# A change to a kernel

A Trainium2 kernel in raw Bass. Each change is traced through the code before it is run; then its result is given, and at the end why.

## The inputs

From the reference program:

~~~python
kernel_name = 'mk_hybrid_d1_jaxref_r8_f259c6'
~~~

The reference program's inputs, by name, type and shape:

~~~text
L0_attn_a_x: float32 [16, 256, 128]
L0_attn_a_head_dim_mask: int32 [128]
L0_attn_a_w_q: float32 [128, 128]
L0_attn_a_w_k: float32 [128, 128]
L0_attn_a_w_v: float32 [128, 128]
L0_attn_a_w_o: float32 [128, 128]
L0_attn_b_attn_W: float32 [128, 384]
L0_attn_b_attn_b: float32 [384]
L0_attn_b_out_W: float32 [128, 128]
L0_attn_b_out_b: float32 [128]
L0_ffn_router_w: float32 [128, 8]
L0_ffn_w1: float32 [8, 128, 512]
L0_ffn_b1: float32 [8, 512]
L0_ffn_w2: float32 [8, 512, 128]
L0_ffn_b2: float32 [8, 128]
L0_ffn_sw1: float32 [128, 512]
L0_ffn_sb1: float32 [512]
L0_ffn_sw2: float32 [512, 128]
L0_ffn_sb2: float32 [128]
~~~

## The kernel

This version passes the check below. Parts that the changes do not touch are left out, as marked.

~~~python
import math
from contextlib import ExitStack
import concourse.bass as bass
from concourse import mybir
ALU = mybir.AluOpType
ACT = mybir.ActivationFunctionType
AX = mybir.AxisListType
F32 = mybir.dt.float32
BF16 = mybir.dt.bfloat16
F32R = mybir.dt.float32r
I32 = mybir.dt.int32
U32 = mybir.dt.uint32
P = 128
SEQS, SEQ, D = 16, 256, 128
T = SEQS * SEQ
NT = T // P
PAIRS = SEQS // 2
E, F = 8, 512
FT = F // P
CAP = min(max(4, math.ceil(2 * 1.25 * T / E)), T)
CH = 2
CHUNKS = CAP // P // CH
NCH = E * CHUNKS
PIECES = T // (CH * P)
FRONT = (10, 10)
ITEMS = PIECES + NCH
SLOT_TILES = E * CHUNKS * CH
RING = 5
ROWS = 10
XR = 136
BLK = 32
# ... lines 32 to 38 stand in the diff
QUERY_EXP, KEY_EXP = 52, -61
SHARED_SCALE = 0.1
HEADS, HD = 16, 8
GRP = HEADS // 4
LAYERS = 2
# ... lines 44 to 50 stand in the diff
    if value > 0:
        eng.wait_ge(sem, value)
# ... lines 53 to 56 left out
def item_of_chunk(l, c):
    return ITEMS * l + FRONT[l] + c
def item_of_piece(l, p):
    return ITEMS * l + (p if p < FRONT[l] else p + NCH)
def valid(pair):
    return 0 <= pair < PAIRS
# ... lines 63 to 67 left out
def build(nc, x_in, hd_mask, w_q, w_k, w_v, w_o, attn_W, attn_b, out_W, out_b, router_w,
          w1, b1, w2, b2, sw1, sb1, sw2, sb2, out):
    with ExitStack() as ctx:
        def sb(name, shape, dt=F32):
            return ctx.enter_context(nc.sbuf_tensor(name, shape, dt))
# ... lines 73 to 79 stand in the diff
        ident = sb("ident", [P, P])
        before = sb("before", [P, P], BF16)
        ones_bf = sb("ones_bf", [P, P], BF16)
        rev = sb("rev", [P, E])
        neg_half = sb("neg_half", [P, 4])
# ... lines 85 to 90 stand in the diff
        wo_m = sb("wo_m", [P, D])
        m_qk = sb("m_qk", [P, D])
# ... lines 93 to 96 left out
        b2_b = sb("b2_b", [P, E, D]); sb2_b = sb("sb2_b", [P, D])
        x = sb("x", [P, NT, D])
        xnT_all = sb("xnT_all", [P, T])
        xr = sb("xr", [P, NT, XR])
# ... lines 101 to 103 left out
        xn = sb("xn", [P, 4, D])
# ... lines 105 to 120 stand in the diff
            yo = shared_place.enter_context(nc.sbuf_tensor("yo", [P, RING, CH, D], F32))
        xg = xg_all[:, 0:RING * CH * D].rearrange("p (r i e) -> p r i e", r=RING, e=BLK)
        x_id = xg_all[:, RING * CH * D:].rearrange("p (r j k) -> p r j k", r=RING, j=CH)
# ... lines 124 to 131 left out
        oT = sb("oT", [P, GRP, SEQ])
# ... lines 133 to 137 left out
        hT = sb("hT", [P, 2, FT, CH * P])
# ... lines 139 to 144 stand in the diff
        qkv_w = sb("qkv_w", [P, HEADS, 3, HD]); w3 = sb("w3", [P, 3, HEADS, HD]); ow = sb("ow", [P, D])
        bv_b = sb("bv_b", [P, HEADS, HD]); ob_b = sb("ob_b", [P, D]); bq_s = sb("bq_s", [P, 1])
        S = Signals()
        S.const_pool = sem("const_pool")
        S.const_dve = sem("const_dve")
        S.x_head = sem("x_head")
        S.x_second = sem("x_second")
        S.x_tail = sem("x_tail")
        S.w_in = sem("w_in")
        S.wqkv_in = sem("wqkv_in")
        S.w_moe_in = sem("w_moe_in")
        S.bias_in = sem("bias_in")
        S.bias_tr = sem("bias_tr")
        S.bias_set = sem("bias_set")
        S.w_tr = sem("w_tr")
        S.w_trs = sem("w_trs")
        S.wfold_mm = sem("wfold_mm")
        S.wfold = sem("wfold")
        S.zero_set = sem("zero_set")
        S.slots_zeroed = sem("slots_zeroed")
        S.rows_zeroed = sem("rows_zeroed")
        S.bdk_zeroed = sem("bdk_zeroed")
        S.key_mask = sem("key_mask")
        S.key_mask_in = sem("key_mask_in")
        S.query_mask = sem("query_mask")
        S.query_mask_out = sem("query_mask_out")
        S.ln_stats = sem("ln_stats")
        S.ln_mv = sem("ln_mv")
        S.ln_ve = sem("ln_ve")
        S.ln_rstd = sem("ln_rstd")
        S.xn_ready = sem("xn_ready")
        S.xn_tr = sem("xn_tr")
        S.xnT_ready = sem("xnT_ready")
        S.gv_done = sem("gv_done")
        S.gT_ready = sem("gT_ready")
        S.v_ready = sem("v_ready")
        S.scores_done = sem("scores_done")
        S.max_ready = sem("max_ready")
        S.probs_ready = sem("probs_ready")
        S.probs_tr = sem("probs_tr")
        S.pT_ready = sem("pT_ready")
        S.y_done = sem("y_done")
        S.rsum_ready = sem("rsum_ready")
        S.attn_added = sem("attn_added")
        S.ln2_stats = sem("ln2_stats")
        S.ln2_mv = sem("ln2_mv")
        S.ln2_ve = sem("ln2_ve")
        S.ln2_rstd = sem("ln2_rstd")
        S.ln_nb = sem("ln_nb")
        S.ln2_nb = sem("ln2_nb")
        S.ln_nm = sem("ln_nm")
        S.ln2_nm = sem("ln2_nm")
        S.xn2_ready = sem("xn2_ready")
        S.xn2_tr = sem("xn2_tr")
        S.xn2T_ready = sem("xn2T_ready")
        S.logits_done = sem("logits_done")
        S.lead = sem("lead")
        S.exped = sem("exped")
        S.second = sem("second")
        S.counts_done = sem("counts_done")
        S.placed = sem("placed")
        S.limits = sem("limits")
        S.gated = sem("gated")
        S.slots1 = sem("slots1")
# ... lines 209 to 215 stand in the diff
        S.sw1_split = sem("sw1_split")
        S.w1_split = sem("w1_split")
        S.bias_added = sem("bias_added")
        S.h_done = sem("h_done")
        S.h_ready = sem("h_ready")
        S.yo_done = sem("yo_done")
        S.yo_ready = sem("yo_ready")
        S.w1_in0 = sem("w1_in0")
# ... lines 224 to 235 stand in the diff
        S.init_b = sem("init_b")
        S.tb_done = sem("tb_done")
        S.tb_ready = sem("tb_ready")
        S.qk_done = sem("qk_done")
        S.qk32_ready = sem("qk32_ready")
        S.vb_done = sem("vb_done")
        S.vb_ready = sem("vb_ready")
        S.hilo_hi = sem("hilo_hi")
        S.hilo_done = sem("hilo_done")
        S.qks_stored0 = sem("qks_stored0")
        S.qks_stored1 = sem("qks_stored1")
        S.bdk_in0 = sem("bdk_in0")
        S.bdk_in1 = sem("bdk_in1")
        S.qc_in0 = sem("qc_in0")
        S.qc_in1 = sem("qc_in1")
        S.a_done = sem("a_done")
        S.amax_done = sem("amax_done")
        S.negT_done = sem("negT_done")
        S.neg_set = sem("neg_set")
        S.c_done = sem("c_done")
        S.exp_done = sem("exp_done")
        S.aff_done = sem("aff_done")
        S.pv_done = sem("pv_done")
        S.ot_ready = sem("ot_ready")
        S.otr_done = sem("otr_done")
        S.osum_ready = sem("osum_ready")
        S.on_ready = sem("on_ready")
        S.onT_done = sem("onT_done")
        S.onT_ready = sem("onT_ready")
        S.pr_done = sem("pr_done")
        S.xb_added = sem("xb_added")
        S.ob_added = sem("ob_added")
        S.v_set = sem("v_set")
        gat = [sem(f"loaded{k}") for k in range(RING)]
        sca = [sem(f"scattered{k}") for k in range(RING)]
        y_back = [sem(f"y_back{k}") for k in range(PAIRS)]
# ... lines 272 to 286 stand in the diff
            if w < 4:
                return bank[(4, 6)[w % 2]]
# ... lines 289 to 292 left out
        def _(sp):
# ... lines 294 to 299 left out
            zeros = xg_all[:, :]
# ... lines 301 to 314 left out
            def weights(ge):
                h, e = ge % 2, ge % E
                sm = (S.w1_in0, S.w1_in1)[h]
                if ge >= 2:
                    l, last = (ge - 2) // E, CHUNKS * ((ge - 2) % E) + CHUNKS - 1
                    sp.wait_ge(S.yo_done, item_of_chunk(l, last) + 1)
                    sp.wait_ge(S.w1_split, ge - 1)
                sp.dma_start(w1_s[h][:, :], w1[e:e + 1, :, :].rearrange("a p f -> p (a f)")).then_inc(sm, 16)
                sp.dma_start(w2_s[h][:, :, :], w2[e:e + 1, :, :].rearrange("a (f p) d -> p (a f) d", p=P)).then_inc(sm, 16)
# ... lines 324 to 330 stand in the diff
                    sp.dma_start(xg[BLK * b:BLK * b + BLK, g % RING, :, :], by_block[:, :, BLK * b:BLK * b + BLK]).then_inc(gat[g % RING], 16)
                sp.dma_start(x_id[:, g % RING, :, :], rows[:, D:XR].rearrange("(j p) k -> p j k", j=CH)).then_inc(gat[g % RING], 16)
            def chunk_loads(l):
# ... lines 334 to 338 left out
                for c in range(NCH):
                    if c + RING < NCH:
                        load(l, c + RING)
                    if c % CHUNKS == 1 and CHUNKS < c < NCH - CHUNKS:
                        weights(E * l + c // CHUNKS + 1)
# ... lines 344 to 354 stand in the diff
                sp.wait_ge(S.hilo_done, n + 1)
# ... lines 356 to 359 left out
                sp.dma_start(qc[96:P, par, :, :].bitcast(F32).rearrange("p g (a q) -> p (g a) q", a=2), mask_rows.unsqueeze(1).broadcast_to([32, 2 * GRP, P])).then_inc(q_in, 16)
                sp.wait_ge(rows_stored, 16 * t + 16)
                rows = qk_rows[par].rearrange("(g r) a b t -> r g a b t", g=GRP)
# ... lines 363 to 371 left out
                for part, half in enumerate((0, 0, 1)):
# ... lines 373 to 389 stand in the diff
            for par in range(2):
                sp.dma_start(bdk[96:P, par, 1 - par:GRP, :, :].bitcast(F32).rearrange("p g j t -> p g (j t)"),
                             src.broadcast_to([32, GRP - 1 + par, 4 * SEQ])).then_inc(S.key_mask_in, 16)
            sp.wait_ge(S.query_mask, SPAN + 1)
# ... lines 394 to 397 left out
            weights(E)
# ... lines 399 to 422 stand in the diff
                return ins.then_inc(S.const_pool, 1)
            const(pool.memset(ident[:, :], 0.0))
# ... lines 425 to 428 left out
            const(pool.affine_select(out=ident[:, :], in_=ident[:, :], compare_op=ALU.not_equal, fill=1.0,
                                     base=0, pattern=[[-1, P]], channel_multiplier=1))
            const(pool.affine_select(out=before[:, :], in_=before[:, :], compare_op=ALU.is_gt, fill=0.0,
                                     base=0, pattern=[[1, P]], channel_multiplier=-1))
# ... lines 433 to 436 left out
            const(pool.iota(base_row[0:1, 0:E], [[-CAP, E]], base=-CAP, channel_multiplier=0, allow_small_or_imprecise_dtypes=True))
            const(pool.iota(base_row[0:1, E:2 * E], [[CAP, E]], base=0, channel_multiplier=0, allow_small_or_imprecise_dtypes=True))
# ... lines 439 to 444 stand in the diff
            assert n_const == N_CONST_POOL, n_const
            def key_masks():
                rows = bdk[96:P, 0, 0, 0, 0:P]
                pool.memset(rows.bitcast(F32), -2.0 ** (KEY_EXP + STEP * SPAN)).then_inc(S.key_mask, 1)
                for m in range(SPAN, 0, -1):
                    pool.wait_ge(S.key_mask, SPAN - m + 1)
                    pool.affine_select(out=rows, in_=rows, compare_op=ALU.is_ge, pattern=[[1, P]], channel_multiplier=-SPAN,
                                       base=4 * SPAN - m, fill=-2.0 ** (KEY_EXP + STEP * (m - 1)) if m > 1 else 0.0).then_inc(S.key_mask, 1)
                pool.wait_ge(S.key_mask, SPAN + 1)
                pool.affine_select(out=rows, in_=rows, compare_op=ALU.is_ge, pattern=[[0, P]], channel_multiplier=1,
                                   base=-4, fill=0.0).then_inc(S.key_mask, 1)
# ... lines 456 to 465 left out
            def query_masks():
                rows = qc[96:P, 0, 0, 0:P]
                pool.memset(rows.bitcast(F32), 0.0).then_inc(S.query_mask, 1)
                for l in range(SPAN):
                    pool.wait_ge(S.query_mask, l + 1)
                    pool.affine_select(out=rows, in_=rows, compare_op=ALU.not_equal, pattern=[[1, P]], channel_multiplier=-SPAN,
                                       base=4 * SPAN - l, fill=2.0 ** (QUERY_EXP - STEP * l)).then_inc(S.query_mask, 1)
# ... lines 473 to 498 left out
            def dispatch(l, k):
# ... lines 500 to 506 left out
                if k == 0:
                    if l == 0:
                        pool.wait_ge(S.slots_zeroed, 16)
                    else:
                        pool.wait_ge(S.xg_used, NCH)
                pool.indirect_dma_start(x_slots, bass.IndirectOffsetOnAxis(ap=slot_u[:, c, t:t + 1], axis=0),
                                        xr[:, t, :], None, bounds_check=last_slot, oob_is_err=False
                                        ).then_inc(S.slots1 if c else slots2[n % 2], 16)
# ... lines 515 to 529 stand in the diff
                pool.wait_ge(S.const_pool, N_CONST_POOL)
# ... lines 531 to 632 left out
        def _(pe):
# ... lines 634 to 861 left out
            def values(t, par, g):
                n = 2 * t + par
                U = GRP * n + g
                pe.wait_ge(S.aff_done, U + 1)
                if g == 0:
                    pe.wait_ge(S.v_set, n + 1)
                if g == 0:
                    need(pe, S.ot_ready, n)
                c0 = (g // 2) * SEQ
                for kt in range(2):
                    for j in range(4):
                        if kt == 0:
                            rhs = pt[:, g % 2, j // 2, (j % 2) * SEQ:(j % 2) * SEQ + SEQ]
                        else:
                            rhs = pt[:, g % 2, 2, j * P:j * P + P]
                        m = pe.matmul(OB[32 * j:32 * j + 32, c0 + kt * P:c0 + SEQ], v_ext[:, par, kt, 4 * g + j, :], rhs,
                                      start=(kt == 0 and g % 2 == 0), stop=(kt == 1 and g % 2 == 1))
                m.then_inc(S.pv_done, 1)
# ... lines 880 to 1014 left out
            pe.wait_ge(S.yo_ready, ITEMS - 2)
            pe.wait_ge(S.init_b, 1)
            for i in range(-1, PAIRS):
                attn_b_pair(i)
# ... lines 1019 to 1036 stand in the diff
                act.dma_start(dst[:, :], src).then_inc(S.wqkv_in, 16)
            act.dma_start(wo[:, :], w_o).then_inc(S.w_in, 16)
# ... lines 1039 to 1123 left out
            def first_chunk(l):
# ... lines 1125 to 1132 left out
                for b in range(BY_SP_FIRST, D // BLK):
                    act.dma_start(xg[BLK * b:BLK * b + BLK, g % RING, :, :], by_block[:, :, BLK * b:BLK * b + BLK]).then_inc(gat[g % RING], 16)
            def moe(l, start, upto):
                last = PAIRS * (l + 1) - 1
                for w in range(start, upto):
# ... lines 1138 to 1140 left out
                    if l == 0 and w == 0:
# ... lines 1142 to 1163 stand in the diff
                n = 2 * t + par
                act.wait_ge(S.pv_done, GRP * (n + 1))
                need(act, S.otr_done, n)
                act.activation(oT[:, 0:2, :].rearrange("p g t -> p (g t)"), OB[:, :], ACT.Copy).then_inc(S.ot_ready, 1)
# ... lines 1168 to 1172 left out
            def first_rows():
                rows = qk_rows[0].rearrange("(g r) a b t -> r g a b t", g=GRP)
# ... lines 1175 to 1284 left out
        def _(dve):
# ... lines 1286 to 1327 left out
            def over_e(a):
                return a.unsqueeze(2).broadcast_to([P, 4, E])
# ... lines 1330 to 1348 left out
            def second(n, k):
                q, done = n % PAIRS, SECOND * n + k
                mk = MK[:, 4 * q:4 * q + 4, :]
                if k == 0:
                    dve.wait_ge(S.exped, n + 1)
                    dve.wait_ge(S.lead, LEAD * (n + 1))
                    dve.scalar_tensor_tensor(out=t2[:, :, :], in0=mk[:, :, E:2 * E], scalar=0.5, in1=G[:, 4 * q:4 * q + 4, :],
                                             op0=ALU.is_lt, op1=ALU.mult).then_inc(S.second, 1)
# ... lines 1357 to 1365 stand in the diff
                    dve.tensor_reduce(r4[:, :], t3[:, :, :], AX.X, ALU.max).then_inc(S.second, 1)
                elif k == 5:
                    dve.tensor_tensor(mk[:, :, 0:E], t3[:, :, :], over_e(r4[:, :]), ALU.is_equal).then_inc(S.second, 1)
                elif k == 6:
                    dve.tensor_reduce(cnt[:, :], mk.rearrange("p t e -> p e t"), AX.X, ALU.add).then_inc(S.second, 1)
# ... lines 1371 to 1396 left out
            def limits(l, k):
                done = LIMITS * l + k
                slots = lambda a: a[:, :].rearrange("p (e s) -> p e s", e=E)
                over_s = lambda a: a[:, :].unsqueeze(2).broadcast_to([P, E, SLOT_TILES // E])
                if k == 0:
                    dve.wait_ge(S.counts_done, PAIRS * (l + 1))
                    dve.scalar_tensor_tensor(out=lim1[:, :], in0=bank[5][:, 384 + E:384 + 2 * E], scalar=float(CAP), in1=first_slot[:, :],
                                             op0=ALU.min, op1=ALU.add).then_inc(S.limits, 1)
                elif k == 1:
                    dve.scalar_tensor_tensor(out=lim2[:, :], in0=bank[5][:, 384:384 + E], scalar=-1.0, in1=end_slot[:, :],
                                             op0=ALU.mult, op1=ALU.add).then_inc(S.limits, 1)
                elif k == 2:
# ... lines 1409 to 1463 stand in the diff
                dve.wait_ge(S.scores_done, n + 1)
                dve.tensor_reduce(negmax[:, par, :], SC_[par][:, :].rearrange("p (q k) -> p q k", q=2), AX.X, ALU.max,
                                  negate=True).then_inc(S.max_ready, 1)
            def inverse_sums(n):
                dve.wait_ge(S.probs_ready, n + 1)
                dve.reciprocal(rsum[:, n % 2, :], psums[:, n % 2, :]).then_inc(S.rsum_ready, 1)
            def add_attn(n):
                dve.wait_ge(S.y_done, n + 1)
                dve.wait_ge(S.rsum_ready, n + 1)
                for q in range(2):
                    xs = x[:, 2 * n + q, :]
# ... lines 1475 to 1578 left out
            def bias_add(l, q):
                xs = x[:, 4 * q:4 * q + 4, :]
# ... lines 1581 to 1592 left out
            def rows_of(l, c):
                g = NCH * l + c
                dve.wait_ge(gat[g % RING], 16 * CHUNK_LOADS * (g // RING + 1))
# ... lines 1596 to 1609 stand in the diff
                    return
# ... lines 1611 to 1619 stand in the diff
                    c = w - FRONT[l]
# ... lines 1621 to 1634 left out
                    elif l == 0 and w == 2:
                        for k in range(SECOND):
                            second(last, k)
                    elif l == 0 and w == 3:
# ... lines 1639 to 1663 stand in the diff
                        for k in range(LIMITS):
                            limits(l, k)
# ... lines 1666 to 1670 left out
                        gates(l, c - 5)
# ... lines 1672 to 1707 stand in the diff
                if k == 0:
# ... lines 1709 to 1753 left out
            def attn_b_pair(i):
                for h in range(2):
                    for g in range(GRP):
# ... lines 1757 to 1784 left out
                        if again and g == 3:
                            placed(PAIRS + i - 3, 3, MB)
# ... lines 1787 to 1794 stand in the diff
                            stats_b(i + 2)
# ... lines 1796 to 1856 left out
            for i in range(-1, PAIRS):
# ... lines 1858 to 1868 stand in the diff
def kernel(**inputs):
# ... lines 1870 to 1882 left out
~~~

## The check

Each version is built for the chip and then run in the instruction-level simulator with its race detector on. The run must end, and the outputs must be finite and agree with the reference within bounds. A version can fail by a data race, a semaphore race, a deadlock, NaN or inf, wrong values, a read of memory that it has not written, or a refusal by the build. The simulator fills memory that was never written with NaN and refuses most reads of bytes that still belong to an earlier tile. The race detector takes semaphore waits and drains, with what follows from them, as order. Queue order serves between TensorE's matmuls and transposes, except in the row-tile case below; on another engine it does not order a compute instruction's write after an earlier compute instruction's read, whatever the distance. It also counts as data races, when nothing orders them, two engines on one PSUM bank and 32-partition quadrant, reads included; two matmuls from different row tiles of one tiling mode into one bank and quadrant; and two Pool instructions in which different Q7 cores both read or both write the same 16 partitions, the cores being counted from each operand's start partition. A wait on an engine's compute instruction covers its earlier compute instructions. Most reads of SBUF or PSUM bytes last written under another tensor's name are refused, padding included.

## Change 1, to the kernel above

~~~diff
--- before.py
+++ after.py
@@ -32,7 +32,6 @@
 CHUNK_LOADS = D // BLK + 1
 BY_SP_FIRST = 2
 FAR = 65536.0
-OUT = 4.0 * T
 EPS = 1e-5
 TINY = 1.1920928955078125e-07
 STEP, SPAN = 27, 5
@@ -44,7 +43,7 @@
 WB_LOADS = 11
 QUAD = 4 * P
 LEAD, SECOND, PLACED = 5, 8, 5
-LIMITS, GATES = 7, 14
+LIMITS, GATES = 7, 11
 START = 4
 BY_SP = 7
 def need(eng, sem, value):
@@ -73,7 +72,7 @@
         def sem(name):
             return ctx.enter_context(nc.semaphore(name))
         x_slots = nc.dram_tensor("x_slots", [E * CAP, XR], F32).ap()
-        y_rows = nc.dram_tensor("y_rows", [2 * T, D], F32).ap()
+        y_rows = nc.dram_tensor("y_rows", [LAYERS * T + E * CAP, D], F32).ap()
         qk_rows = nc.dram_tensor("qk_rows", [2, P, 2, 2, SEQ], F32).ap()
         mask_rows = nc.dram_tensor("mask_rows", [32, P], F32).ap()
         bank = [ctx.enter_context(nc.psum_tensor(f"bank{k}", [P, 512], F32)) for k in range(8)]
@@ -85,6 +84,7 @@
         base_row = sb("base_row", [P, 32], BF16)
         first_slot = sb("first_slot", [P, E]); end_slot = sb("end_slot", [P, E])
         slot_id = sb("slot_id", [P, SLOT_TILES])
+        slot_dump = sb("slot_dump", [P, SLOT_TILES])
         wq = sb("wq", [P, D]); wk = sb("wk", [P, D]); wv = sb("wv", [P, D]); wo = sb("wo", [P, D])
         mask_i = sb("mask_i", [P, 1], I32); mask_f = sb("mask_f", [P, 1])
         wT = sb("wT", [P, 3, D])
@@ -105,16 +105,16 @@
         xnT = sb("xnT", [P, 2, SEQ]); v_s = sb("v_s", [P, 2, 2, D])
         negmax = sb("negmax", [P, 2, 2]); psums = sb("psums", [P, 2, 2]); rsum = sb("rsum", [P, 2, 2])
         r1 = sb("r1", [P, 4]); S_ = sb("S_", [P, 4, E]); t1 = sb("t1", [P, 4, E]); r2 = sb("r2", [P, 4])
-        r3 = sb("r3", [P, 4]); t2 = sb("t2", [P, 4, E]); t3 = sb("t3", [P, 4, E]); r4 = sb("r4", [P, 4])
+        t2 = sb("t2", [P, 4, E]); t3 = sb("t3", [P, 4, E]); r4 = sb("r4", [P, 4])
         cnt = sb("cnt", [P, 2 * E]); sel = sb("sel", [P, 4, 2, 2 * E]); far = sb("far", [P, 4, 2])
         G = sb("G", [P, NT, E]); MK = sb("MK", [P, NT, 2 * E], BF16); acc = sb("acc", [P, 2, 2 * E], BF16)
         RR = sb("RR", [P, NT, 4]); slot_u = sb("slot_u", [P, 2, NT], U32)
-        lim1 = sb("lim1", [P, E]); lim2 = sb("lim2", [P, E]); ge1 = sb("ge1", [P, SLOT_TILES]); ge2 = sb("ge2", [P, SLOT_TILES])
+        lim1 = sb("lim1", [P, E]); lim2 = sb("lim2", [P, E]); is_first = sb("is_first", [P, SLOT_TILES]); live = sb("live", [P, SLOT_TILES])
         row_add = sb("row_add", [P, SLOT_TILES])
         zs = sb("zs", [P, NT]); gx = sb("gx", [P, NT, E]); es = sb("es", [P, NT]); den = sb("den", [P, NT])
-        gk = sb("gk", [P, 2, NT]); gate = sb("gate", [P, 2, NT])
+        gk = sb("gk", [P, NT]); gate = sb("gate", [P, NT])
         with ExitStack() as shared_place:
-            y_all = shared_place.enter_context(nc.sbuf_tensor("y_all", [P, 2, NT, D], F32))
+            y_all = shared_place.enter_context(nc.sbuf_tensor("y_all", [P, NT, D], F32))
         bdk = sb("bdk", [P, 2, GRP, 4, SEQ], F32R)
         with ExitStack() as shared_place:
             xg_all = shared_place.enter_context(nc.sbuf_tensor("xg_all", [P, RING * CH * XR], F32))
@@ -139,6 +139,8 @@
         w1_s = [sb(f"w1_s{k}", [P, F]) for k in range(2)]
         w2_s = [sb(f"w2_s{k}", [P, FT, D]) for k in range(2)]
         row_cur = sb("row_cur", [P, ROWS, CH], U32)
+        share = sb("share", [P, ROWS, CH])
+        b2_share = sb("b2_share", [P, 2, CH, D])
         yab = sb("yab", [P, 2, 4, D])
         v_ext = sb("v_ext", [P, 2, 2, HEADS, 32])
         negp = sb("negp", [P, 2, P])
@@ -209,7 +211,6 @@
         S.slots2_even = sem("slots2_even")
         S.slots2_odd = sem("slots2_odd")
         S.xg_used = sem("xg_used")
-        S.row_set = sem("row_set")
         S.xT_hi = sem("xT_hi")
         S.xT_ready = sem("xT_ready")
         S.w1_hi = sem("w1_hi")
@@ -224,12 +225,11 @@
         S.w1_in1 = sem("w1_in1")
         S.y_in0 = sem("y_in0")
         S.y_in1 = sem("y_in1")
-        S.comb = sem("comb")
         S.y_used = sem("y_used")
         S.tail_scaled = sem("tail_scaled")
-        S.diag_set = sem("diag_set")
-        S.tail_mm = sem("tail_mm")
-        S.tail_half_dve = sem("tail_half_dve")
+        S.b2_shared = sem("b2_shared")
+        S.share_set = sem("share_set")
+        S.tail_last = sem("tail_last")
         S.tail_dve = sem("tail_dve")
         S.stored = sem("stored")
         S.wb_in = sem("wb_in")
@@ -272,15 +272,9 @@
         slots2 = (S.slots2_even, S.slots2_odd)
         x_rows = x_in.rearrange("b (h p) d -> p (b h) d", p=P)
         out_rows = out.rearrange("b (h p) d -> p (b h) d", p=P)
-        N_CONST_POOL, KEY_MASK_STEPS = 16, SPAN + 8
+        N_CONST_POOL, KEY_MASK_STEPS = 17, SPAN + 8
         block = ctx.enter_context(nc.Block())
-        TAIL_SCALE = {54: (0, 1, 2), 55: (3, 4, 5)}
-        BY_PE = 6
-        diag_places = (v_ext[:, :, :, :, :].rearrange("p a k (h i) r -> p (a k h) (i r)", i=4),
-                       oT[:, :, :].rearrange("p g (j q) -> p (g j) q", q=P))
-        def diag(k):
-            return diag_places[k // 16][:, k % 16, :]
-        pe_bank = {6: bank[5], 7: bank[4]}
+        BY_ACT = {54: 4, 55: 6}
         def quad_pieces(l, q):
             return max(item_of_piece(l, 2 * q), item_of_piece(l, 2 * q + 1)) + 1
         def yb(w, l):
@@ -324,7 +318,7 @@
             def load(l, c):
                 g = NCH * l + c
                 need(sp, S.xg_used, g - RING + 1)
-                need(sp, S.row_set, g - RING + 1)
+                need(sp, S.share_set, g - RING + 1)
                 rows = x_slots[CH * P * c:CH * P * (c + 1), :]
                 by_block = rows.rearrange("(i r) d -> r i d", r=BLK)
                 for b in range(BY_SP_FIRST if c == 0 else D // BLK):
@@ -344,11 +338,10 @@
             def rows_back(l):
                 for r in range(RING):
                     sp.wait_ge(sca[r], 32 * (NCH // RING) * (l + 1))
-            y_in = (S.y_in0, S.y_in1)
-            def y_load(p, c):
-                need(sp, (S.comb, S.y_used)[c], p)
-                rows = y_rows[c * T + QUAD * p:c * T + QUAD * (p + 1), :].rearrange("(q t) d -> q t d", q=P)
-                sp.dma_start(yab[:, c, :, :], rows).then_inc(y_in[c], 16)
+            def y_load(p):
+                need(sp, S.y_used, p - 1)
+                rows = y_rows[QUAD * p:QUAD * (p + 1), :].rearrange("(q t) d -> q t d", q=P)
+                sp.dma_start(yab[:, p % 2, :, :], rows).then_inc((S.y_in0, S.y_in1)[p % 2], 16)
             def restack(t, par):
                 n = 2 * t + par
                 rows_stored, k_in, q_in = ((S.qks_stored0, S.bdk_in0, S.qc_in0), (S.qks_stored1, S.bdk_in1, S.qc_in1))[par]
@@ -373,17 +366,17 @@
                     sp.dma_start(qc[32 * part:32 * part + 32, par, :, :].bitcast(F32), rows[:, :, half, 0, :]).then_inc(q_in, 16)
             def attn_b_pair(i):
                 for h in range(2):
-                    if valid(i + 3):
-                        y_load(i + 3, h)
+                    if h == 0 and valid(i + 3):
+                        y_load(i + 3)
                     if valid(i + 1):
                         restack(i + 1, h)
             weights(0)
             weights(1)
-            sp.dma_start(y_rows.rearrange("(p a r) d -> p a (r d)", p=P, a=8), zeros[:, 0:8 * D].unsqueeze(1).broadcast_to([P, 8, 8 * D])
+            sp.dma_start(y_rows[0:2 * T].rearrange("(p a r) d -> p a (r d)", p=P, a=8), zeros[:, 0:8 * D].unsqueeze(1).broadcast_to([P, 8, 8 * D])
                          ).then_inc(S.rows_zeroed, 16)
             sp.wait_ge(S.rows_zeroed, 16)
             sp.dma_start(bdk[0:96, :, :, :, :].bitcast(F32).rearrange("p a g j t -> p (a g j t)"),
-                         y_rows.rearrange("(p r) d -> p (r d)", p=P)[0:96]).then_inc(S.bdk_zeroed, 16)
+                         y_rows[0:2 * T].rearrange("(p r) d -> p (r d)", p=P)[0:96]).then_inc(S.bdk_zeroed, 16)
             sp.wait_ge(S.bdk_zeroed, 16)
             sp.wait_ge(S.key_mask, KEY_MASK_STEPS)
             src = bdk[96:P, 0, 0, :, :].bitcast(F32).rearrange("p j t -> p (j t)").unsqueeze(1)
@@ -399,24 +392,25 @@
             weights(E + 1)
             rows_back(0)
             for p in range(2):
-                for c in range(2):
-                    y_load(p, c)
+                y_load(p)
             for i in range(-1, PAIRS + 1):
                 attn_b_pair(i)
             chunk_loads(1)
             rows_back(1)
             for q in range(PAIRS):
-                for c in range(2):
-                    rows = y_rows[c * T + QUAD * q:c * T + QUAD * (q + 1), :].rearrange("(p t) d -> p t d", p=P)
-                    sp.dma_start(y_all[:, c, 4 * q:4 * q + 4, :], rows).then_inc(y_back[q], 16)
+                rows = y_rows[T + QUAD * q:T + QUAD * (q + 1), :].rearrange("(p t) d -> p t d", p=P)
+                sp.dma_start(y_all[:, 4 * q:4 * q + 4, :], rows).then_inc(y_back[q], 16)
             for q in range(PAIRS):
-                sp.wait_ge(S.tail_dve, q + 1)
+                if q < PAIRS - 1:
+                    sp.wait_ge(S.tail_dve, q + 1)
+                else:
+                    sp.wait_ge(S.yo_ready, ITEMS * LAYERS)
                 sp.dma_start(out_rows[:, 4 * q:4 * q + 4, :], x[:, 4 * q:4 * q + 4, :]).then_inc(S.stored, 16)
             sp.wait_ge(S.stored, 16 * PAIRS)
         @block.gpsimd
         def _(pool):
             n_const = 0
-            last_slot, last_row = pool.to_reg(E * CAP - 1), pool.to_reg(2 * T - 1)
+            last_slot, last_row = pool.to_reg(E * CAP - 1), pool.to_reg(LAYERS * T + E * CAP - 1)
             def const(ins):
                 nonlocal n_const
                 n_const += 1
@@ -439,6 +433,7 @@
             const(pool.iota(first_slot[:, :], [[CAP, E]], base=0, channel_multiplier=0, allow_small_or_imprecise_dtypes=True))
             const(pool.iota(end_slot[:, :], [[CAP, E]], base=CAP, channel_multiplier=0, allow_small_or_imprecise_dtypes=True))
             const(pool.iota(slot_id[:, :], [[CH * P, NCH], [P, CH]], base=0, channel_multiplier=1, allow_small_or_imprecise_dtypes=True))
+            const(pool.iota(slot_dump[:, :], [[CH * P, NCH], [P, CH]], base=LAYERS * T, channel_multiplier=1, allow_small_or_imprecise_dtypes=True))
             const(pool.iota(xr[:, :, D].rearrange("p (q j) -> p q j", j=4), [[QUAD, PAIRS], [1, 4]], base=0, channel_multiplier=4,
                             allow_small_or_imprecise_dtypes=True))
             const(pool.memset(xr[:, :, D + 1:XR], 0.0))
@@ -515,15 +510,15 @@
             def scatter(l, c):
                 g = NCH * l + c
                 pool.wait_ge(S.yo_ready, item_of_chunk(l, c) + 1)
-                pool.wait_ge(S.row_set, g + 1)
-                if c == 0:
-                    if l == 0:
-                        pool.wait_ge(S.bdk_zeroed, 16)
-                    else:
-                        pool.wait_ge(S.y_used, PAIRS)
+                pool.wait_ge(S.share_set, g + 1)
+                if g == 0:
+                    pool.wait_ge(S.bdk_zeroed, 16)
+                if g > 0 and c % CHUNKS == 0:
+                    for r in range(RING):
+                        pool.wait_ge(sca[r], 32 * (g // RING))
                 for j in range(CH):
                     pool.indirect_dma_start(y_rows, bass.IndirectOffsetOnAxis(ap=row_cur[:, g % ROWS, j:j + 1], axis=0),
-                                            yo[:, g % RING, j, :], None, bounds_check=last_row, oob_is_err=False
+                                            yo[:, g % RING, j, :], None, bounds_check=last_row, oob_is_err=True, compute_op=ALU.add
                                             ).then_inc(sca[g % RING], 16)
             def attn_a():
                 rstd_of(0, 1)
@@ -1019,18 +1014,6 @@
             attn_b_end()
             moe(1, START, ITEMS)
             second_mm(1, ITEMS - 1)
-            pe.wait_ge(S.diag_set, 16)
-            pe.wait_ge(S.limits, LIMITS * LAYERS)
-            pe.wait_ge(S.xT_ready, ITEMS * LAYERS)
-            pe.wait_ge(S.h_ready, ITEMS * LAYERS - 1)
-            for q in range(BY_PE, PAIRS):
-                pe.wait_ge(y_back[q], 32)
-                for j in range(4):
-                    k = 8 * (q - BY_PE) + 2 * j
-                    out_ = pe_bank[q][:, j * P:(j + 1) * P]
-                    pe.matmul(out_, diag(k), y_all[:, 0, 4 * q + j, :], start=True, stop=False)
-                    m = pe.matmul(out_, diag(k + 1), y_all[:, 1, 4 * q + j, :], start=False, stop=True)
-                m.then_inc(S.tail_mm, 1)
         @block.scalar
         def _(act):
             for dst, src in ((wq, w_q), (wk, w_k), (wv, w_v)):
@@ -1142,22 +1125,25 @@
                         r_copy(last)
                     elif l == 0 and w == 1:
                         gate_exps(last)
-                    c = w - FRONT[l] - 24
-                    if l == 1 and 0 <= c < 8:
-                        for k in range(2 * c, 2 * c + 2):
-                            diagonal(k)
-                    if l == 1 and w in TAIL_SCALE:
-                        for q in TAIL_SCALE[w]:
-                            scale_tail(q)
-            def diagonal(k):
-                t = 4 * BY_PE + k // 2
-                act.wait_ge(S.gated, GATES * LAYERS)
-                act.activation(diag(k), ident[:, :], ACT.Copy, scale=gate[:, k % 2, t:t + 1]).then_inc(S.diag_set, 1)
+                    if 0 <= w - FRONT[l] < NCH:
+                        b2_scaled(l, w - FRONT[l])
+                    if l == 1 and w in BY_ACT:
+                        scale_tail(BY_ACT[w])
+            def b2_scaled(l, c):
+                g = NCH * l + c
+                act.wait_ge(S.share_set, g + 1)
+                if c >= 2:
+                    act.wait_ge(S.yo_ready, item_of_chunk(l, c - 2) + 1)
+                elif l > 0:
+                    act.wait_ge(S.yo_ready, item_of_chunk(l - 1, NCH - 2 + c) + 1)
+                for j in range(CH):
+                    a = act.activation(b2_share[:, c % 2, j, :], b2_b[:, c // CHUNKS, :], ACT.Copy, scale=share[:, g % ROWS, j:j + 1])
+                a.then_inc(S.b2_shared, 1)
             def scale_tail(q):
-                act.wait_ge(y_back[q], 32)
+                act.wait_ge(y_back[q], 16)
                 act.wait_ge(S.gated, GATES * LAYERS)
                 for t in range(4 * q, 4 * q + 4):
-                    a = act.activation(y_all[:, 1, t, :], y_all[:, 1, t, :], ACT.Copy, scale=gate[:, 1, t:t + 1])
+                    a = act.activation(y_all[:, t, :], y_all[:, t, :], ACT.Copy, scale=gate[:, t:t + 1])
                 a.then_inc(S.tail_scaled, 1)
             AB, CB, OB, MB, XB, ZB = bank[0:2], bank[2:4], bank[4], bank[5], bank[6], bank[7]
             def o_copy(t, par):
@@ -1357,9 +1343,9 @@
                     return
                 dve.wait_ge(S.second, done)
                 if k == 1:
-                    dve.tensor_reduce(r3[:, :], t2[:, :, :], AX.X, ALU.max).then_inc(S.second, 1)
+                    dve.tensor_reduce(xr[:, 4 * q:4 * q + 4, D + 1], t2[:, :, :], AX.X, ALU.max).then_inc(S.second, 1)
                 elif k == 2:
-                    dve.tensor_tensor(t3[:, :, :], t2[:, :, :], over_e(r3[:, :]), ALU.is_equal).then_inc(S.second, 1)
+                    dve.tensor_tensor(t3[:, :, :], t2[:, :, :], over_e(xr[:, 4 * q:4 * q + 4, D + 1]), ALU.is_equal).then_inc(S.second, 1)
                 elif k == 3:
                     dve.tensor_tensor(t3[:, :, :], t3[:, :, :], rev_b, ALU.mult).then_inc(S.second, 1)
                 elif k == 4:
@@ -1409,55 +1395,48 @@
                     dve.wait_ge(S.limits, done)
                     dve.tensor_tensor(lim2[:, :], lim2[:, :], lim1[:, :], ALU.max).then_inc(S.limits, 1)
                 elif k == 3:
-                    dve.tensor_tensor(slots(ge1), slots(slot_id), over_s(lim1), ALU.is_ge).then_inc(S.limits, 1)
+                    if l == 1:
+                        dve.wait_ge(S.share_set, NCH)
+                    dve.tensor_tensor(slots(is_first), slots(slot_id), over_s(lim1), ALU.is_lt).then_inc(S.limits, 1)
                 elif k == 4:
                     dve.wait_ge(S.limits, done)
-                    dve.tensor_tensor(slots(ge2), slots(slot_id), over_s(lim2), ALU.is_ge).then_inc(S.limits, 1)
+                    dve.tensor_tensor(slots(live), slots(slot_id), over_s(lim2), ALU.is_ge).then_inc(S.limits, 1)
                 elif k == 5:
                     dve.wait_ge(S.limits, done)
-                    dve.tensor_scalar(ge2[:, :], ge2[:, :], -OUT, None, ALU.mult).then_inc(S.limits, 1)
+                    dve.tensor_tensor(live[:, :], live[:, :], is_first[:, :], ALU.add).then_inc(S.limits, 1)
                 else:
                     dve.wait_ge(S.limits, done)
                     if l == 1:
-                        dve.wait_ge(S.row_set, NCH)
-                    dve.scalar_tensor_tensor(out=row_add[:, :], in0=ge1[:, :], scalar=T + OUT, in1=ge2[:, :],
-                                             op0=ALU.mult, op1=ALU.add).then_inc(S.limits, 1)
+                        dve.wait_ge(S.share_set, NCH)
+                    dve.scalar_tensor_tensor(out=row_add[:, :], in0=live[:, :], scalar=0.5, in1=slot_dump[:, :],
+                                             op0=ALU.is_lt, op1=ALU.mult).then_inc(S.limits, 1)
             def gates(l, k):
                 done = GATES * l + k
                 if k > 0:
                     dve.wait_ge(S.gated, done)
-                m2, m1 = MK[:, :, 0:E], MK[:, :, E:2 * E]
-                lim = lim1[:, :].unsqueeze(1).broadcast_to([P, NT, E])
                 if k == 0:
                     a = dve.tensor_reduce(zs[:, :], G[:, :, :], AX.X, ALU.add)
                 elif k == 1:
-                    dve.reciprocal(zs[:, :], zs[:, :])
-                    a = dve.tensor_tensor(gx[:, :, :], G[:, :, :], m1, ALU.mult)
+                    lim = lim1[:, :].unsqueeze(1).broadcast_to([P, NT, E])
+                    a = dve.tensor_tensor(gx[:, :, :], MK[:, :, 0:E], lim, ALU.mult)
                 elif k == 2:
-                    a = dve.tensor_reduce(gk[:, 0, :], gx[:, :, :], AX.X, ALU.add)
+                    a = dve.tensor_reduce(es[:, :], gx[:, :, :], AX.X, ALU.add)
                 elif k == 3:
-                    a = dve.tensor_tensor(gx[:, :, :], G[:, :, :], m2, ALU.mult)
+                    a = dve.scalar_tensor_tensor(out=es[:, :], in0=RR[:, :, 0], scalar=-1.0, in1=es[:, :], op0=ALU.mult, op1=ALU.is_ge)
                 elif k == 4:
-                    a = dve.tensor_reduce(gk[:, 1, :], gx[:, :, :], AX.X, ALU.add)
+                    a = dve.tensor_tensor(gk[:, :], xr[:, :, D + 1], es[:, :], ALU.mult)
                 elif k == 5:
-                    a = dve.tensor_tensor(gx[:, :, :], m2, lim, ALU.mult)
+                    a = dve.scalar_tensor_tensor(out=den[:, :], in0=RR[:, :, 3], scalar=float(CAP), in1=gk[:, :], op0=ALU.is_lt, op1=ALU.add)
                 elif k == 6:
-                    a = dve.tensor_reduce(es[:, :], gx[:, :, :], AX.X, ALU.add)
+                    a = dve.reciprocal(zs[:, :], zs[:, :])
                 elif k == 7:
-                    dve.scalar_tensor_tensor(out=gk[:, 0, :], in0=RR[:, :, 3], scalar=float(CAP), in1=gk[:, 0, :], op0=ALU.is_lt, op1=ALU.mult)
-                    a = dve.scalar_tensor_tensor(out=es[:, :], in0=RR[:, :, 0], scalar=-1.0, in1=es[:, :], op0=ALU.mult, op1=ALU.is_ge)
+                    a = dve.tensor_tensor(den[:, :], den[:, :], zs[:, :], ALU.mult)
                 elif k == 8:
-                    a = dve.tensor_tensor(gk[:, 1, :], gk[:, 1, :], es[:, :], ALU.mult)
+                    a = dve.tensor_scalar(den[:, :], den[:, :], TINY, None, ALU.max)
                 elif k == 9:
-                    a = dve.tensor_tensor(gk[:, :, :], gk[:, :, :], zs[:, :].unsqueeze(1).broadcast_to([P, 2, NT]), ALU.mult)
-                elif k == 10:
-                    a = dve.tensor_tensor(den[:, :], gk[:, 0, :], gk[:, 1, :], ALU.add)
-                elif k == 11:
-                    a = dve.tensor_scalar(den[:, :], den[:, :], TINY, None, ALU.max)
-                elif k == 12:
                     a = dve.reciprocal(den[:, :], den[:, :])
                 else:
-                    a = dve.tensor_tensor(gate[:, :, :], gk[:, :, :], den[:, :].unsqueeze(1).broadcast_to([P, 2, NT]), ALU.mult)
+                    a = dve.tensor_tensor(gate[:, :], zs[:, :], den[:, :], ALU.mult)
                 a.then_inc(S.gated, 1)
             def maxes(n):
                 par = n % 2
@@ -1596,14 +1575,19 @@
                 if c == 0:
                     dve.wait_ge(S.limits, LIMITS * (l + 1))
                 need(dve, sca[g % RING], 32 * ((g - ROWS) // RING + 1))
-                dve.tensor_tensor(row_cur[:, g % ROWS, :], x_id[:, g % RING, :, 0], row_add[:, CH * c:CH * c + CH], ALU.add
-                                  ).then_inc(S.row_set, 1)
+                dve.scalar_tensor_tensor(out=row_cur[:, g % ROWS, :], in0=x_id[:, g % RING, :, 0], scalar=float(l * T),
+                                         in1=row_add[:, CH * c:CH * c + CH], op0=ALU.add, op1=ALU.max)
+                need(dve, S.yo_ready, item_of_chunk(*divmod(g - ROWS, NCH)) + 1 if g >= ROWS else 0)
+                dve.tensor_tensor(share[:, g % ROWS, :], x_id[:, g % RING, :, 1], is_first[:, CH * c:CH * c + CH], ALU.max
+                                  ).then_inc(S.share_set, 1)
             def y_copy(l, w):
                 n, p = ITEMS * l + w, piece_of(l, w)
                 rows = yb(w, l)[:, 0:CH * P].rearrange("p (a d) -> p a d", a=CH)
                 dve.wait_ge(S.yo_done, n + 1)
                 if p is not None:
                     dve.wait_ge(S.bias_added, PAIRS * l + p // 2 + 1)
+                    if l == 1 and p // 2 == PAIRS - 1:
+                        dve.wait_ge(S.tail_last, 1)
                     xs = x[:, CH * p:CH * p + CH, :]
                     dve.scalar_tensor_tensor(out=xs, in0=rows, scalar=SHARED_SCALE, in1=xs, op0=ALU.mult, op1=ALU.add
                                              ).then_inc(S.yo_ready, 1)
@@ -1611,9 +1595,11 @@
                 c = w - FRONT[l]
                 g = NCH * l + c
                 need(dve, sca[g % RING], 32 * (g // RING))
-                e = c // CHUNKS
-                dve.tensor_tensor(yo[:, g % RING, :, :], rows, b2_b[:, e:e + 1, :].broadcast_to([P, CH, D]), ALU.add
-                                  ).then_inc(S.yo_ready, 1)
+                dve.wait_ge(S.b2_shared, g + 1)
+                for j in range(CH):
+                    a = dve.scalar_tensor_tensor(out=yo[:, g % RING, j, :], in0=rows[:, j, :], scalar=share[:, g % ROWS, j:j + 1],
+                                                 in1=b2_share[:, c % 2, j, :], op0=ALU.mult, op1=ALU.add)
+                a.then_inc(S.yo_ready, 1)
             def moe(l, start, upto):
                 last = PAIRS * (l + 1) - 1
                 for w in range(start, upto):
@@ -1639,25 +1625,21 @@
                         for k in range(PLACED):
                             placed(last, k, bank[5])
                     if l == 1 and w == ITEMS - 2:
-                        tail_half(0)
-                        tail_half(1)
+                        tail(1)
+                    if l == 1 and w == ITEMS - 1:
+                        tail_add(4)
                     if l == 0 and w == ITEMS - 3:
-                        combine(0, 0)
-                        combine(0, 1)
+                        combine(0)
                         stats_b(0)
                     if c % CHUNKS == 3 and 0 <= c < NCH - CHUNKS:
                         w1_split(E * l + c // CHUNKS + 1)
                     if w > 0 and c != -1:
                         y_copy(l, w - 1)
+                    if l == 1 and w == ITEMS - 3:
+                        tail(0)
                     if l == 1 and w == ITEMS - 2:
-                        tail_add(0)
-                        tail_half(2)
-                    if l == 1 and w == ITEMS - 1:
-                        tail_add(1)
-                        tail_half(3)
-                        tail_add(2)
-                        tail_half(4)
-                        tail_add(3)
+                        tail(2)
+                        tail(3)
                     if w < FRONT[l] and w % 2 == 0:
                         bias_add(l, w // 2)
                     if w == (4, 5)[l]:
@@ -1672,36 +1654,30 @@
                     if l == 0 and w == ITEMS - 2:
                         for j in range(4):
                             norm_b(0, j)
-            def tail_half(q):
-                dve.wait_ge(y_back[q], 32)
+            def tail(q):
+                dve.wait_ge(y_back[q], 16)
+                dve.wait_ge(S.gated, GATES * LAYERS)
+                if q == PAIRS - 1:
+                    dve.wait_ge(S.bias_added, PAIRS * LAYERS)
+                else:
+                    dve.wait_ge(S.yo_ready, quad_pieces(1, q))
+                for t in range(4 * q, 4 * q + 4):
+                    a = dve.scalar_tensor_tensor(out=x[:, t, :], in0=y_all[:, t, :], scalar=gate[:, t:t + 1],
+                                                 in1=x[:, t, :], op0=ALU.mult, op1=ALU.add)
+                a.then_inc(S.tail_last if q == PAIRS - 1 else S.tail_dve, 1)
+            def tail_add(q):
                 dve.wait_ge(S.yo_ready, quad_pieces(1, q))
-                for t in range(4 * q, 4 * q + 4):
-                    a = dve.scalar_tensor_tensor(out=x[:, t, :], in0=y_all[:, 0, t, :], scalar=gate[:, 0, t:t + 1],
-                                                 in1=x[:, t, :], op0=ALU.mult, op1=ALU.add)
-                a.then_inc(S.tail_half_dve, 1)
-            def tail_add(q):
+                dve.wait_ge(S.tail_scaled, tuple(BY_ACT.values()).index(q) + 1)
                 xs = x[:, 4 * q:4 * q + 4, :]
-                if q < BY_PE:
-                    dve.wait_ge(S.tail_half_dve, q + 1)
-                    dve.wait_ge(S.tail_scaled, q + 1)
-                    other = y_all[:, 1, 4 * q:4 * q + 4, :]
-                else:
-                    dve.wait_ge(S.yo_ready, ITEMS * LAYERS)
-                    dve.wait_ge(S.tail_mm, q - BY_PE + 1)
-                    other = pe_bank[q][:, :].rearrange("p (t d) -> p t d", t=4)
-                dve.tensor_tensor(xs, xs, other, ALU.add).then_inc(S.tail_dve, 1)
-            y_in = (S.y_in0, S.y_in1)
-            def combine(q, c):
-                dve.wait_ge(y_in[c], 16 * (q + 1))
-                if c == 0:
-                    dve.wait_ge(S.yo_ready, quad_pieces(0, q))
-                else:
-                    dve.wait_ge(S.comb, q + 1)
+                dve.tensor_tensor(xs, xs, y_all[:, 4 * q:4 * q + 4, :], ALU.add).then_inc(S.tail_dve, 1)
+            def combine(q):
+                dve.wait_ge((S.y_in0, S.y_in1)[q % 2], 16 * (q // 2 + 1))
+                dve.wait_ge(S.yo_ready, quad_pieces(0, q))
                 for j in range(4):
                     t = 4 * q + j
-                    a = dve.scalar_tensor_tensor(out=x[:, t, :], in0=yab[:, c, j, :], scalar=gate[:, c, t:t + 1],
+                    a = dve.scalar_tensor_tensor(out=x[:, t, :], in0=yab[:, q % 2, j, :], scalar=gate[:, t:t + 1],
                                                  in1=x[:, t, :], op0=ALU.mult, op1=ALU.add)
-                a.then_inc((S.comb, S.y_used)[c], 1)
+                a.then_inc(S.y_used, 1)
             AB, CB, OB, MB, XB, ZB = bank[0:2], bank[2:4], bank[4], bank[5], bank[6], bank[7]
             def max_b(t, par, g, k):
                 U = 2 * GRP * t + GRP * par + g
@@ -1787,8 +1763,8 @@
                             placed(PAIRS + i - 3, 4, MB)
                         if first:
                             lead(PAIRS + i - 2, 2)
-                        if h == 0 and g in (1, 3) and valid(i + 2):
-                            combine(i + 2, g // 2)
+                        if h == 0 and g == 3 and valid(i + 2):
+                            combine(i + 2)
                         if again and g < 2:
                             second(PAIRS + i - 3, 4 * g + 3)
                         if g == 1 and h == 1 and valid(i + 2):
@@ -1858,11 +1834,10 @@
                 attn_b_pair(i)
             attn_b_end()
             moe(1, START, ITEMS)
-            tail_half(5)
-            tail_add(4)
+            tail(5)
+            tail(PAIRS - 1)
+            tail_add(6)
             y_copy(1, ITEMS - 1)
-            for q in range(5, PAIRS):
-                tail_add(q)
 _INS = ['L0_attn_a_x', 'L0_attn_a_head_dim_mask', 'L0_attn_a_w_q', 'L0_attn_a_w_k', 'L0_attn_a_w_v', 'L0_attn_a_w_o',
         'L0_attn_b_attn_W', 'L0_attn_b_attn_b', 'L0_attn_b_out_W', 'L0_attn_b_out_b', 'L0_ffn_router_w', 'L0_ffn_w1',
         'L0_ffn_b1', 'L0_ffn_w2', 'L0_ffn_b2', 'L0_ffn_sw1', 'L0_ffn_sb1', 'L0_ffn_sw2', 'L0_ffn_sb2']
~~~

### Trace

1. Hunks in order.
 - Constants: `OUT` removed, `GATES` 14 to 11.
 - `y_rows` becomes `[LAYERS * T + E * CAP, D]`. `slot_dump`, `share` and `b2_share` are new, `r3` is gone, and `ge1`/`ge2` become `is_first`/`live`. `gk`, `gate` and `y_all` lose their factor of 2.
 - Semaphores `row_set`, `comb`, `diag_set`, `tail_mm` and `tail_half_dve` go. `b2_shared`, `share_set` and `tail_last` come.
 - `N_CONST_POOL` becomes 17; the diag/PE tail tables are replaced by `BY_ACT`.
 - SP: `load` waits on `share_set`, there is one `y_load` per quad with parity buffers, zeroing covers `[0:2*T]`, and the stores have new waits.
 - Pool: one more iota; `scatter` adds into DRAM and waits on the ring every fifth chunk.
 - PE: the tail matmuls are removed.
 - ACT: `b2_scaled` is new, `scale_tail` changes, `diagonal` is removed.
 - DVE: `second`, `limits`, `gates`, `rows_of`, `y_copy`, `moe`, `tail`, `tail_add`, `combine` and the closing calls change.

2. Sizes. T = 4096, E = 8, CAP = ceil(1280) = 1280, CHUNKS = 5, NCH = 40, PIECES = 16, ITEMS = 56, PAIRS = 8. `y_rows` has 8192 + 10240 = 18432 rows. `slot_dump` runs from 8192 to 8192 + 10239 = 18431, which equals `last_row`. The index stays in range, so `oob_is_err=True` is not triggered. `y_all` shrinks by 16 KiB per partition, far more than the additions take.

3. Row choice. `is_first` is slot < lim1; `live` is (slot >= lim2) + `is_first`; `row_add` is `slot_dump` where live < 0.5, else 0. `row_cur` is max(id + l*T, row_add). A live slot gives id + l*T; an empty one gives at least 8192, above any id + T <= 8191. Stale layer 0 ids in layer 1 are therefore covered.

4. Do two adds to one row overlap? The Trainium skill's DMA page warns that another write landing inside an accumulate's read and write is lost. Five chunks of one expert hold distinct tokens. At `c % CHUNKS == 0` the Pool queue waits `sca[r] >= 32 * (g // RING)` for all r: at g = 5, 32 each; at g = 40, 256 each; both are full counts. A token's second expert adds only after the first expert's five chunks have landed. Dump rows are reused only between layers, also behind that wait.

5. Are destination rows initialised? Rows 0 to 8191 are zeroed, and `g == 0` waits on `bdk_zeroed`, which follows `rows_zeroed`. Dump rows 8192 and up are not zeroed, yet the add reads them. At most 8192 of the 10240 slots are live, so some dump rows are always added to, and hold NaN afterwards. No printed line reads them: `y_load` ends at row 4095, and the final loads cover 4096 to 8191. Whether the add's own read of the destination is refused is not settled by a printed line, so this remains an open risk.

6. Values. G's largest entry is taken as 1 (its exponential is in lines left out), `xr[..., D+1]` holds the second best, and `share` = max(second, is_first) gives 1 or the second weight. `y_copy` forms rows*share + b2*share. `gates` has k = 0 to 10: den = (kept first) + (kept second), times 1/z, floored at TINY, inverted, times 1/z. That matches the old pair of gates factored through one sum. Each step waits on `gated` of the one before it.

7. `b2_share` has two places. ACT at chunk c >= 2 waits for `yo_ready` of chunk c-2, and layer 1's c = 0 waits for item of chunk 38. The `share` place of g-10 is rewritten only after `yo_ready` of g-10, and that `y_copy` had waited on `b2_shared`, so ACT's read is done. `row_cur` carries no increment, but the `share_set` of the next DVE instruction covers it. The position of `rows_of` within `moe` is in a part left out.

8. `combine(q)` has two buffers. `y_load(p)` needs `y_used >= p - 1`, which means that combine p-2 has finished. Waits on `y_in[q%2]` are 16*(q//2+1), with a single load in flight per semaphore. `combine` reads `gate` without a wait of its own, but the load follows `rows_back(0)`, thus the last scatter and a late `yo_ready` from DVE. The read is ordered.

9. The tail's stores. DVE increments `tail_dve` in the order tail(0) at w = 53, tail(1), tail(2), tail(3) at w = 54, tail_add(4) at w = 55, then tail(5) and tail_add(6). That is seven increments, for SP's quads 0 to 6, in index order. `tail_add(4)` needs `tail_scaled >= 1` from ACT at w = 54, where `scale_tail(4)` itself waits on `y_back[4]` and `gated`. The scatters behind it end with item 49, so no cycle arises there.

10. Quad 7 goes another way: `tail(PAIRS - 1)` adds into x and increments `tail_last`, and `y_copy` on its pieces waits first:
 `if l == 1 and p // 2 == PAIRS - 1: dve.wait_ge(S.tail_last, 1)`.
 Which pieces meet it? p // 2 == 7 means p = 14 and 15. By `item_of_piece`, p >= 10 gives p + 40, so items w = 54 and w = 55.

11. Where are these two copies issued? The closing DVE code is `moe(1, START, ITEMS)`, `tail(5)`, `tail(PAIRS - 1)`, `tail_add(6)`, `y_copy(1, ITEMS - 1)`. The last, item 55, comes after `tail(7)`. Item 54 is issued inside `moe`, by `if w > 0 and c != -1: y_copy(l, w - 1)` at w = 55. There c counts chunks from `FRONT` (as `w1_split(E * l + c // CHUNKS + 1)` uses it), so c = 45, not -1, and the call is made.

12. Can anything release it? `tail_last` is incremented only by `a.then_inc(S.tail_last if q == PAIRS - 1 else S.tail_dve, 1)`, with q = 7. The calls to `tail` are 0, 1, 2, 3, 5 and 7; q = 7 occurs once, after `moe` has been issued. The name `tail` is new, so unchanged omitted lines cannot call it. No other engine increments the semaphore. At w = 55 the DVE queue holds: `tail_add(4)`, the wait on `yo_done >= 111`, `bias_added >= 16`, then `tail_last >= 1`, and `tail(7)` stands behind that on the same queue. The Trainium skill's PSUM page calls the VectorE queue strict FIFO, so the increment never gets past the wait.

13. Effects elsewhere: `yo_ready` stays at 110, below 112, so SP's wait for quad 7 never clears. `tail_dve` stays at 5, so SP already stops at quad 5's store. The block cannot end. This holds on every schedule, whatever the data.

14. Weighing. Certain: the DVE self-wait on `tail_last` at layer 1, w = 55. Possible but unsettled: the accumulate's read of never-written dump rows, which would strike earlier, in layer 0. Lesser: the unseen place of `rows_of`. The forecast is a hang at the end of the second layer's MoE.

Verdict before the run: it deadlocks (chance of passing: 3 in 100).

### Result

The version deadlocked.

~~~text
DeadlockException: Deadlock detected!
simulate(): machine quiescent with 6 timeline(s) still parked — deadlock:
  Core 0: DVE waits for an instruction of its own.
  Core 0: DVE is stuck at I-14418 (TensorScalarPtr, kernel.py:1592): tail_last (Sem182) is 0 and must be >= 1. DVE I-14432 (TensorScalarPtr, kernel.py:1665) would add 1, but comes 10 instructions after this wait, on the same engine.
  Core 0: PE is stuck at I-14448 (EventSemaphore, just after kernel.py:799): barrier_Pool_Activation_PE_DVE_SP_release (Sem97) is 0 and must be >= 1. PL I-14455 (EventSemaphore) would add 4, but comes 1 instruction after I-14454, where PL is stuck.
  Core 0: PL is stuck at I-14454 (EventSemaphore, just after kernel.py:520): barrier_Pool_Activation_PE_DVE_SP_gather (Sem96) is 2 and must be >= 4. DVE I-14449 (Drain, just after kernel.py:1592) would add 1, but comes 16 instructions after I-14418, where DVE is stuck; 1 more instruction would add to it.
  Core 0: SP is stuck at I-1078 (DMACopy, kernel.py:408): tail_dve (Sem183) is 5 and must be >= 6. DVE I-14425 (TensorScalarPtr, kernel.py:1665) would add 1, but comes 5 instructions after I-14418, where DVE is stuck; 1 more instruction would add to it.
  Core 0: ACT is stuck at I-14446 (EventSemaphore, just after kernel.py:1146): barrier_Pool_Activation_PE_DVE_SP_release (Sem97) is 0 and must be >= 1. PL I-14455 (EventSemaphore) would add 4, but comes 1 instruction after I-14454, where PL is stuck.
~~~

## Trying a fix

Step 12 found this fault: DVE I-14418, in `y_copy`, needs `tail_last` >= 1, and I-14432, from `tail(PAIRS - 1)`, stands behind it on DVE. SP's `tail_dve` 5 follows. With item 54's wait kept, the call must precede item 54's copy; dropping that wait alone would unorder the two updates of quad 7.

~~~diff
--- before.py
+++ after.py
@@ -1629,4 +1629,5 @@
                     if l == 1 and w == ITEMS - 1:
                         tail_add(4)
+                        tail(PAIRS - 1)
                     if l == 0 and w == ITEMS - 3:
                         combine(0)
@@ -1836,5 +1837,4 @@
             moe(1, START, ITEMS)
             tail(5)
-            tail(PAIRS - 1)
             tail_add(6)
             y_copy(1, ITEMS - 1)
~~~

At w = 55 `tail(PAIRS - 1)` now precedes both copies that wait on `tail_last`. It needs `y_back[7]`, whose load follows scatters that end with item 49, plus `gated` and `bias_added` >= 16, which the item 54 copy needed at this place already. The order of `tail_dve` stays. The remaining risk is a race or wrong value hidden behind the hang, such as the adds onto unwritten dump rows; those were issued before the stop without a refusal. Chance of passing: 85 in 100.

The patched version passed the check.

The run confirms that both quad 7 copies now find `tail_last` raised and that the outputs agree; the patched version was not run on a chip. The patch cures the fault and keeps the change whole. What it gives up is freedom: on the in-order queue of DVE, `tail(5)`, which does not use quad 7's rows, now also stands behind `y_back[7]`, which `tail(PAIRS - 1)` awaits. Item 54's copy was meant to stand behind it in any case, through `tail_last`. The run also bears out the forecast on the dump rows, for the simulator only.

## Why change 1 failed

The deciding rule is that a wait cannot be met by a later instruction of its own in-order queue. The Trainium skill's PSUM page calls the VectorE queue strict FIFO.

Before the change `y_copy` had no wait on any tail instruction. The tail waited for `yo_ready` instead, so the copies came first and the order ran one way only. A chip would hang on the failing version too (not run).

The trace in hindsight. The trace's forecast was right. Steps 10 to 12 decided it, and step 13's stop at quad 5 agrees with the message.

Step 2 is wrong to set the 16 KiB that `y_all` loses against the additions. The `with ExitStack() as shared_place:` around `y_all` closes before `bdk` is allocated, and `bdk` takes 32 KiB per partition in that place, as much as the old `y_all` did. The shrink therefore frees nothing there. That the buffers fit is shown by the build having gone through.

Step 5's doubt, an accumulate that reads never-written dump rows, is settled for the simulator: the patched version keeps those rows and is not refused. Nothing is settled for the chip, though no printed line reads the dump rows back.

Step 6 rested on left-out lines for G's largest entry, step 7 for the place of `rows_of`, and step 8 partly for when `gates` runs. Step 11 inferred `moe`'s c, and I-14418 confirms that the call is made.

To carry over. When a new wait is put in a helper that is called from more than one place, list every index that meets its condition and compare each call's place with the increments that the wait counts on that same in-order engine. If the increment is then moved ahead of those calls, check that nothing it waits for depends on them.
